# A change to a kernel

A Trainium2 kernel in raw Bass. Each change is traced through the code before it is run; then its result is given, and at the end why.

## The inputs

The reference program's inputs, by name, type and shape:

~~~text
x: float32 [2, 512, 128]
ctx_768: float32 [2, 154, 96]
mask_1x1xSxS2_bk0: bool [1, 1, 512, 154]
L0_xattn_ln_gamma: float32 [128]
L0_xattn_ln_beta: float32 [128]
L0_xattn_Wq: float32 [128, 1024]
L0_xattn_Wkv: float32 [96, 2048]
L0_xattn_Wo: float32 [1024, 128]
L0_xattn_bo: float32 [128]
L0_ffn_gate_w: float32 [8, 128]
L0_ffn_up_w: float32 [8, 128, 128]
L0_ffn_up_b: float32 [8, 128]
L0_ffn_down_w: float32 [8, 128, 128]
L0_ffn_down_b: float32 [8, 128]
L0_ffn_sh_up_w: float32 [128, 128]
L0_ffn_sh_up_b: float32 [128]
L0_ffn_sh_down_w: float32 [128, 128]
L0_ffn_sh_down_b: float32 [128]
L1_xattn_Wq: float32 [128, 512]
L1_xattn_Wk: float32 [96, 512]
L1_xattn_Wv: float32 [96, 512]
L1_xattn_Wo: float32 [512, 128]
L1_xattn_bo: float32 [128]
L1_ffn_Wq: float32 [128, 128]
L1_ffn_Wk: float32 [128, 128]
L1_ffn_Wv: float32 [128, 128]
L1_ffn_Wo: float32 [128, 128]
L1_ffn_g1: float32 [128]
L1_ffn_b1: float32 [128]
L1_ffn_g2: float32 [128]
L1_ffn_b2: float32 [128]
L1_ffn_Wg: float32 [128, 8]
L1_ffn_W1: float32 [8, 128, 64]
L1_ffn_W2: float32 [8, 64, 128]
~~~

## The kernel

This version passes the check below. Parts that the changes do not touch are left out, as marked.

~~~python
import struct
from contextlib import ExitStack
import concourse.bass as bass
from concourse import mybir
F32 = mybir.dt.float32
BF16 = mybir.dt.bfloat16
U32 = mybir.dt.uint32
ALU = mybir.AluOpType
ACT = mybir.ActivationFunctionType
AX = mybir.AxisListType
P = 128
EPS = 1e-5
# ... lines 13 to 15 left out
def build(nc, t, out):
    B, S, D = t["x"].shape
    _, T, C = t["ctx_768"].shape
    QT = S // P
# ... lines 20 to 25 left out
    E = t["L0_ffn_up_w"].shape[0]
# ... lines 27 to 38 left out
    with ctx:
        def sb(name, shape, dt=F32):
            return ctx.enter_context(nc.sbuf_tensor(name, shape, dt))
        def sem(name):
            return ctx.enter_context(nc.semaphore(name))
# ... lines 44 to 59 left out
        OT = late[:, 0:2 * S].rearrange("p (c s) -> p c s", s=S)
        xh = sb("xh", [P, B, QT, D])
        xT = sb("xT", [P, B, S])
        ident = sb("ident", [P, P])
        identb = sb("identb", [P, P], BF16)
        rows = sb("rows", [16, P])
        cols = sb("cols", [P, 16])
# ... lines 67 to 69 left out
        mv = sb("mv", [P, B, QT, 2])
        ve = sb("ve", [P, B, QT])
        rstd = sb("rstd", [P, B, QT])
# ... lines 73 to 85 left out
        xa = []
# ... lines 87 to 117 left out
        def hidden(n, b):
            if n == 0:
                return R1[:, (E + 1) * b:(E + 1) * (b + 1), :]
            return xa[1].space[:, E // 2 * S * b:E // 2 * S * (b + 1)].rearrange("p (c s) -> p c s", s=S)
# ... lines 122 to 129 left out
        gwr = sb("gwr", [E, D])
        gateT = sb("gateT", [P, E])
        dnb = sb("dnb", [E, D])
        Wg = sb("Wg", [P, E])
        W1 = sb("W1", [P, E, EH])
        W2 = sb("W2", [P, E // 2, D])
        lg = sb("lg", [P, B, QT, E])
        ex = sb("ex", [P, B, QT, E])
        g1 = sb("g1", [P, B, QT, 4])
        top = sb("top", [P, B, QT, 8])
        topi = sb("topi", [P, B, QT, 8], U32)
        topf = sb("topf", [P, B, QT, 8])
        iota = sb("iota", [P, E])
        iotai = sb("iotai", [P, E], mybir.dt.int32)
        oh = sb("oh", [P, B, QT, 2, E])
        comb = sb("comb", [P, B, QT, E])
        combT = xa[0].Wv[0:E, :].rearrange("p (b s) -> p b s", b=B)
        cr = sb("cr", [P, B, QT, E])
# ... lines 148 to 153 stand in the diff
        qkr = m.take(2 * S).rearrange("p (i s) -> p i s", i=2)
        stackq = [m.take(HS // 2 * S // 2, BF16).rearrange("p (c s) -> p c s", s=S) for _ in range(B)]
        stackk = [m.take(HS // 2 * S // 2, BF16).rearrange("p (c s) -> p c s", s=S) for _ in range(B)]
        TERMS = 6 * DS
        wide_v = QT * HS * STRIP
        m.used = xa[0].words - B * wide_v
        VS = [m.take(wide_v) for _ in range(B)]
# ... lines 161 to 168 left out
        pS = [ctx.enter_context(nc.psum_tensor(f"pS{i}", [P, 1024], F32)) for i in range(2)]
        pT = [ctx.enter_context(nc.psum_tensor(f"pT{i}", [P, 512], F32)) for i in range(2)]
        pC = [ctx.enter_context(nc.psum_tensor(f"pC{i}", [P, 512], F32)) for i in range(2)]
        BANK = {f"{r}{i}": b[i] for r, b in (("S", pS), ("T", pT), ("C", pC)) for i in range(2)}
        FULL = {n: sem(f"{n}_full") for n in BANK}
        FREE = {n: sem(f"{n}_free") for n in BANK}
        RING = {"S": ("S0", "S1"), "T": ("T0", "T1"), "C": ("C0", "C1"), "W": ("T0", "T1", "C1"), "A": ("C0",),
                "K": ("T0", "T1", "C0", "C1")}
        uses = {r: 0 for r in RING}
        turns = {n: 0 for n in BANK}
        at = {}
        W = {k: sem(f"ld_{k}") for k in ("x0", "x1", "ctx", "rows", "mask", "Wq0", "Wk0", "Wv0", "Wo0", "bo", "gate",
                                         "upw", "dnw", "Wq1", "Wk1", "Wv1", "Wo1", "Wg", "Ws", "W1", "W2")}
        ident_ready = sem("ident_ready")
        consts = sem("consts")
        ctx_ready = sem("ctx_ready")
        vt_pads = sem("vt_pads")
        exp_ready = sem("exp_ready")
        v_used = sem("v_used")
        p_ready = sem("p_ready")
        nm_ready = sem("nm_ready")
        stats_ready = sem("stats_ready")
        rstd_ready = sem("rstd_ready")
        xh_ready = sem("xh_ready")
        xb_ready = sem("xb_ready")
        mask_ready = sem("mask_ready")
        allow_ready = sem("allow_ready")
        mp_ready = sem("mp_ready")
        lg_ready = sem("lg_ready")
        ex_ready = sem("ex_ready")
        rounded = [sem("q_rounded"), sem("k_rounded")]
        thirds = [sem("q_thirds"), sem("k_thirds")]
        cparts_ready = sem("cparts_ready")
        kpads_ready = sem("kpads_ready")
        wqk_ready = sem("wqk_ready")
        vpads_ready = sem("vpads_ready")
        parked = [sem("q_parked"), sem("k_parked")]
        stacked = [sem("stacked_first"), sem("stacked_others")]
# ... lines 207 to 212 stand in the diff
        block = ctx.enter_context(nc.Block())
        units = [(b, g) for b in range(B) for g in range(HS // G4)]
        PARKS = (3, 4)
        STACK_LOADS = 4
        def filled(eng, key):
            bank, turn = at[key]
            eng.wait_ge(FULL[bank], turn + 1)
            return BANK[bank]
        def freed(key):
            return FREE[at[key][0]]
        def taken(eng, key):
            eng.wait_ge(freed(key), at[key][1] + 1)
# ... lines 225 to 229 left out
        def _(pe):
            mm = nc.tensor.matmul
            tr = nc.tensor.transpose
            def claim(ring, key):
                bank = RING[ring][uses[ring] % len(RING[ring])]
                assert key not in at, key
                at[key] = (bank, turns[bank])
                if turns[bank]:
                    pe.wait_ge(FREE[bank], turns[bank])
                uses[ring] += 1
                turns[bank] += 1
                return BANK[bank]
            def warm(ring, count):
                bank = RING[ring][uses[ring] % len(RING[ring])]
                if turns[bank]:
                    pe.wait_ge(FREE[bank], turns[bank])
                for _ in range(count):
                    mm(BANK[bank][:, 0:S].rearrange("p (q k) -> p q k", q=QT), identb[:, :],
                       identb[:, :].unsqueeze(1).broadcast_to([P, QT, P]), start=True, stop=True)
            def full(key):
                return FULL[at[key][0]]
            def xt(stage, b, ring="C"):
                pe.wait_ge(xh_ready, stage * B + b + 1)
# ... lines 253 to 255 left out
                last.then_inc(full(("xT", stage, b)), 1)
            def context():
                pe.wait_ge(ident_ready, 1)
                warm("K", 6)
                pe.wait_ge(W["ctx"], 32)
# ... lines 261 to 264 left out
                last.then_inc(full("ctxT"), 1)
            def columns():
                pe.wait_ge(W["rows"], 16 * 8)
                ps = claim("K", "cols")
                tr(ps[:, 0:15], rows[0:15, :], ident[0:15, 0:15]).then_inc(full("cols"), 1)
                pe.wait_ge(W["gate"], 16)
                ps = claim("K", "gateT")
                tr(ps[:, 0:E], gwr[:, :], ident[0:E, 0:E]).then_inc(full("gateT"), 1)
            def context_rows(a, what, cs, ring):
                n, w = a.n, {"k": a.Wk, "v": a.Wv}[what]
                if cs[0] == 0:
                    pe.wait_ge(W[f"W{what}{n}"], 16)
                    taken(pe, "ctxT")
                for c in cs:
                    ps = claim(ring, (what + "T", n, c))
                    mm(ps[:, 0:B * T].rearrange("p (b k) -> p b k", b=B), w[0:C, c * P:(c + 1) * P],
                       ctxT[:, :, :], start=True, stop=True).then_inc(full((what + "T", n, c)), 1)
            def folded_values(a, b, g):
                n = a.n
                if (b, g) == (0, 0):
                    pe.wait_ge(W[f"Wo{n}"], 16)
# ... lines 286 to 294 left out
                last.then_inc(full(("vo", n, b, g)), 1)
            def query(a, b, c, ring="T"):
                n = a.n
                if b == 0 and c == 0:
                    pe.wait_ge(W[f"Wq{n}"], 16)
# ... lines 300 to 302 left out
                mm(ps[:, :], a.Wq[:, c * P:(c + 1) * P], xT[:, b, :],
                   start=True, stop=True).then_inc(full(("q", n, b, c)), 1)
            def scores(a, t):
# ... lines 306 to 318 left out
                last.then_inc(full(("s", n, t)), 1)
            def turn(a, t):
# ... lines 321 to 325 left out
                last.then_inc(full(("pt", n, t)), 1)
            def turn_rests(a, row):
# ... lines 328 to 332 left out
                last.then_inc(full(("pr", n, row)), 1)
# ... lines 334 to 346 left out
            def values_rests(a, row):
# ... lines 348 to 354 left out
                last.then_inc(full(("o", n, row)), 1)
# ... lines 356 to 426 left out
            def gate(n, b, ring="C"):
                taken(pe, ("xT", 1 + 3 * n, b))
                if n == 0:
                    taken(pe, "gateT")
                else:
                    pe.wait_ge(W["Wg"], 16)
                ps = claim(ring, ("gate", n, b))
                for q in range(QT):
                    last = mm(ps[:, q * E:(q + 1) * E], xT[:, b, q * P:(q + 1) * P],
                              gateT[:, :] if n == 0 else Wg[:, :], start=True, stop=True)
                last.then_inc(full(("gate", n, b)), 1)
            def up0(b, k):
                if k == 0:
                    pe.wait_ge(W["upw"], 32)
# ... lines 441 to 443 left out
                last.then_inc(full(("up", 0, b, k)), 1)
            def up1(b, e):
                if e == 0:
                    pe.wait_ge(W["W1"], 16)
# ... lines 448 to 451 left out
                last.then_inc(full(("up", 1, b, e)), 1)
            def weight_rows(n, b, ring="C"):
# ... lines 454 to 458 left out
                last.then_inc(full(("cT", n, b)), 1)
                if n == 0:
# ... lines 461 to 463 left out
                    last.then_inc(full(("combT", b)), 1)
            def weights(n, b, e):
                taken(pe, ("cT", n, b))
                if (n, b, e) == (0, 0, 0):
                    pe.wait_ge(consts, 1)
                if n == 0:
                    ps = claim("T", ("cb", n, b, e))
                    last = mm(ps[:, :], selc[:, e, :], cT[:, b, :], start=True, stop=True)
                else:
                    ps = claim("S", ("cb", n, b, e))
                    for i in range(4):
                        last = mm(ps[EH * (i % 2):EH * (i % 2 + 1), S * (i // 2):S * (i // 2 + 1)],
                                  selc[:, 4 * e + i, 0:EH], cT[:, b, :], start=True, stop=True)
                last.then_inc(full(("cb", n, b, e)), 1)
            def downs(n, b, e, qs=range(QT)):
                first, last_e = (-2, E - 1) if n == 0 else (0, E // 2 - 1)
                if e == first and qs[0] == 0:
                    claim("S", ("dn", n, b))
                    pe.wait_ge(W["dnw"] if n == 0 else W["W2"], 48 if n == 0 else 16)
                ps = BANK[at[("dn", n, b)][0]]
                if e == -2:
                    taken(pe, ("combT", b))
                elif e == -1:
                    taken(pe, ("up", n, b, E // 2))
                elif n == 0:
                    taken(pe, ("cb", n, b, e))
                else:
                    taken(pe, ("cb", n, b, e // 2))
                for q in qs:
                    t_ = slice(q * P, (q + 1) * P)
                    if e == -2:
                        h, w = combT[:, b, t_], dnb[:, :]
                    else:
                        k = e % (E + 1) if n == 0 else e
                        h, w = hidden(n, b)[:, k, t_], dnw[:, k, :] if n == 0 else W2[:, k, :]
                    last = mm(ps[:, q * D:(q + 1) * D], h, w, start=(e == first and q == 0),
                              stop=(e == last_e), skip_group_check=True)
                if e == last_e and qs[-1] == QT - 1:
                    last.then_inc(full(("dn", n, b)), 1)
            def ffn0():
# ... lines 504 to 514 left out
                gate(0, 1)
# ... lines 516 to 518 left out
                weights(0, 0, 0)
                weights(0, 0, 1)
                for b in range(B):
                    downs(0, b, -2)
                    downs(0, b, -1)
                    for e in range(E):
                        downs(0, b, e)
                        if b == 0 and e == 3:
                            weight_rows(0, 1)
                        if e + 2 < E:
                            weights(0, b, e + 2)
                        elif b == 0:
                            weights(0, 1, e + 2 - E)
                        if b == 1 and e == 2:
                            xt(2, 0)
                        if b == 1 and e == 4:
                            query(xa[1], 0, 0, "C")
                            query(xa[1], 0, 1, "C")
                        if b == 1 and e == 5:
                            scores(xa[1], 0)
                            query(xa[1], 0, 2, "C")
                            query(xa[1], 0, 3, "C")
            def ffn1_first(u, kt):
# ... lines 542 to 547 stand in the diff
                    up1(0, 0)
                if (u, kt) == (0, 3):
                    up1(0, 1)
                if (u, kt) == (1, 1):
                    weight_rows(1, 0, "W")
                if u == 1 and kt >= 2:
# ... lines 554 to 573 stand in the diff
                pe.wait_ge(W["Ws"], 64)
                pe.wait_ge(wqk_ready, 2)
                taken(pe, ("xT", 3, b))
                ps = claim("S", ("qk", b))
                for i in range(2):
                    last = mm(ps[:, S * i:S * (i + 1)], Wqk[:, i, :], xT[:, b, :], start=True, stop=True)
                last.then_inc(full(("qk", b)), 1)
            def self_vs(b):
                ps = claim("T", ("vs", b))
                for q in range(QT):
                    last = mm(ps[:, q * D:(q + 1) * D], xT[:, b, q * P:(q + 1) * P], Ws[:, 2, :],
                              start=True, stop=True)
                last.then_inc(full(("vs", b)), 1)
            def self_attention():
                uu, G = units, HS // G4
                pairs = iter([(u, k) for u in range(len(uu)) for k in range(8)])
                def score_pair():
# ... lines 591 to 597 left out
                    ps = claim("S", ("ss", u, k))
# ... lines 599 to 602 left out
                    last.then_inc(full(("ss", u, k)), 1)
                def values(u, kt, pv):
# ... lines 605 to 609 left out
                    last.then_inc(full(("spv", u)) if kt == QT - 1 else p_used, 1)
                def maxima(u):
# ... lines 612 to 616 left out
                    last.then_inc(full(("smT", u)), 1)
                def back(u):
# ... lines 619 to 622 left out
                    last.then_inc(full(("sO", u)), 1)
                def row_outT(b):
# ... lines 625 to 628 left out
                    last.then_inc(full(("onT", b)), 1)
                def row_project(b):
# ... lines 631 to 635 left out
                    last.then_inc(full(("sproj", b)), 1)
# ... lines 637 to 649 left out
                for u in range(len(uu)):
# ... lines 651 to 654 left out
                    for kt in range(QT):
                        for j in range(G4):
                            c, r = (G4 * g + j) // 2, slice(64 * (j % 2), 64 * (j % 2) + TERMS + 2)
                            ps = claim("W", ("sst", u, kt, j))
                            mm(ps[:, :], stackk[b][r, c, kt * P:(kt + 1) * P], stackq[b][r, c, :],
                               start=True, stop=True).then_inc(full(("sst", u, kt, j)), 1)
# ... lines 661 to 666 left out
                            if j == 2 and kt == 1:
                                pv = claim("A", ("spv", u))
# ... lines 669 to 677 left out
                        if u < len(uu) - 1:
                            ffn1_first(u, kt)
                        else:
                            downs(1, 0, kt, (2, 3))
                    values(u, QT - 1, pv)
                back(len(uu) - 1)
                warm("W", 4)
# ... lines 685 to 691 stand in the diff
            columns()
            xt(0, 0, "K")
            context_rows(xa[0], "k", range(2, 4), "K")
            cross0()
            ffn0()
            cross1()
# ... lines 698 to 700 left out
        def _(act):
            A = nc.scalar
            cp = A.copy
            def xt(stage, b):
                ps = filled(act, ("xT", stage, b))
                if stage in (0, 3, 4):
                    c = {0: 0, 3: 2, 4: 4}[stage]
                    if (stage, b) == (0, 0):
                        taken(act, "cols")
                    A.activation(xT[:, b, :], ps[:, :], ACT.Identity, bias=cols[:, c + 1:c + 2],
                                 scale=cols[:, c:c + 1]).then_inc(freed(("xT", stage, b)), 1)
                else:
                    cp(xT[:, b, :], ps[:, :]).then_inc(freed(("xT", stage, b)), 1)
            def context_rows(a, what, cs):
                for c in cs:
                    ps = filled(act, (what + "T", a.n, c))
                    if what == "k":
                        last = cp(a.KT[:, c, :, :].rearrange("p b k -> p (b k)"), ps[:, 0:B * T])
# ... lines 719 to 723 left out
                    last.then_inc(freed((what + "T", a.n, c)), 1)
            def folded_values(a, b, g):
                ps = filled(act, ("vo", a.n, b, g))
                cp(a.VO[:, b, g, :, :].rearrange("p k d -> p (k d)"), ps[:, 0:(G4 + 1) * D])\
                    .then_inc(freed(("vo", a.n, b, g)), 1)
            def query(a, b, c):
                ps = filled(act, ("q", a.n, b, c))
                A.activation(a.QT[b][:, c, :], ps[:, :], ACT.Copy, scale=a.scale).then_inc(freed(("q", a.n, b, c)), 1)
            def self_round(b, k):
                for i in range(2):
# ... lines 734 to 740 left out
                    cp(qk[i][k], src).then_inc(rounded[i], 1)
            def self_vs(b):
                ps = filled(act, ("vs", b))
                act.wait_ge(vpads_ready, b + 1)
                cp(VS[b][:, :, :, 0:DS], ps[:, :].rearrange("p (q h d) -> p q h d", q=QT, h=HS))\
                    .then_inc(freed(("vs", b)), 1)
            def exponentials(a, t):
# ... lines 748 to 761 left out
                for j in range(G4):
                    c, m = 512 * (j % 2) + T * (j // 2), 2 * (j % 2) + j // 2
                    last = A.activation(prob[:, k % PSLOTS, j * T:(j + 1) * T], ps[:, c:c + T], ACT.Exp,
                                        bias=nm[:, k % 4, m:m + 1], accum_out=z[:, k % 4, j:j + 1])
                last.then_inc(freed(("s", n, t)), 1)
            def copy_turned(a, t):
# ... lines 768 to 771 left out
                cp(turned[:, k % 3, :], ps[:, :]).then_inc(freed(("pt", n, t)), 1)
# ... lines 773 to 823 left out
            def gate(n, b):
                act.wait_ge(lg_ready, B * n + b + 1)
                A.activation(ex[:, b, :, :], ex[:, b, :, :], ACT.Exp).then_inc(ex_ready, 1)
            def up0(b, k):
                ps = filled(act, ("up", 0, b, k))
                for i, e in enumerate(range(2 * k, min(2 * k + 2, E + 1))):
                    last = A.activation(hidden(0, b)[:, e, :], ps[:, S * i:S * (i + 1)], ACT.Silu,
                                        bias=cols[:, 6 + e:7 + e])
                last.then_inc(freed(("up", 0, b, k)), 1)
            def up1(b, e):
                ps = filled(act, ("up", 1, b, e))
                A.activation(hidden(1, b)[:, 2 * e:2 * e + 2, :].rearrange("p e s -> p (e s)"), ps[:, :],
                             ACT.Relu).then_inc(freed(("up", 1, b, e)), 1)
            def weight_rows(n, b):
                ps = filled(act, ("cT", n, b))
                cp(cT[:, b, :], ps[0:3 * E, 0:256].bitcast(BF16)).then_inc(freed(("cT", n, b)), 1)
                if n == 0:
                    ps = filled(act, ("combT", b))
                    cp(combT[:, b, :], ps[0:E, :]).then_inc(freed(("combT", b)), 1)
            def ffn0():
# ... lines 844 to 846 left out
                gate(0, 1)
# ... lines 848 to 851 left out
                A.activation(spare[:, :], mhalf[:, 0:1], ACT.Exp)
# ... lines 853 to 857 left out
            def ffn1_first(u, kt):
                u -= len(units) - 3
                if (u, kt) == (0, 0):
                    xt(4, 0)
                if (u, kt) == (0, 2):
                    up1(0, 0)
                if (u, kt) == (0, 3):
                    gate(1, 0)
                    up1(0, 1)
# ... lines 867 to 877 stand in the diff
                    ps = filled(act, ("smT", u))
                    if u >= 2:
                        act.wait_ge(mrow_ready, 16 * 4 * (u - 1))
                    cp(mT[:, u % 2, :], ps[0:8, 0:256].bitcast(BF16)).then_inc(freed(("smT", u)), 1)
                def back(u):
                    ps = filled(act, ("spv", u))
                    cp(OS[:, u % 2, :], ps[:, :]).then_inc(freed(("spv", u)), 1)
                def row_outT(b):
                    ps = filled(act, ("onT", b))
                    cp(OT[:, b, :], ps[:, :]).then_inc(freed(("onT", b)), 1)
# ... lines 888 to 892 left out
                for u in range(len(uu)):
# ... lines 894 to 896 left out
                    for kt in range(QT):
                        if u:
                            if kt < QT - 1:
                                act.wait_ge(p_used, 3 * (u - 1) + kt + 1)
                            else:
                                filled(act, ("spv", u - 1))
                        for j in range(G4):
                            ps = filled(act, ("sst", u, kt, j))
                            A.activation(PT[:, 4 * kt + j, :], ps[:, :], ACT.Exp, scale=SSCALE)\
                                .then_inc(freed(("sst", u, kt, j)), 1)
# ... lines 907 to 913 left out
            act.dma_start(ctxm[:, :, :], t["ctx_768"][:, 0:P, :].rearrange("b k c -> k b c")).then_inc(W["ctx"], 16)
            act.dma_start(ctxr[0:R, :, :], t["ctx_768"][:, P:T, :].rearrange("b k c -> k b c")).then_inc(W["ctx"], 16)
            act.dma_start(xa[0].Wk[0:C, :], t["L0_xattn_Wkv"][:, 0:H0 * DH]).then_inc(W["Wk0"], 16)
            act.dma_start(xa[0].Wq[:, :], t["L0_xattn_Wq"]).then_inc(W["Wq0"], 16)
            act.dma_start(xa[0].Wv[0:C, :], t["L0_xattn_Wkv"][:, H0 * DH:2 * H0 * DH]).then_inc(W["Wv0"], 16)
            ps = filled(act, "ctxT")
            cp(ctxT[:, :, :], ps[0:C, 0:B * T].rearrange("c (b k) -> c b k", b=B)).then_inc(freed("ctxT"), 1)
            context_rows(xa[0], "k", (0,))
            ps = filled(act, "cols")
            cp(cols[:, 0:15], ps[:, 0:15]).then_inc(freed("cols"), 1)
            ps = filled(act, "gateT")
            cp(gateT[:, :], ps[:, 0:E]).then_inc(freed("gateT"), 1)
# ... lines 926 to 933 left out
        def _(dve):
            V = nc.vector
            tt = V.tensor_tensor
            def seq(ins):
                link(dve, "dve", ins)
            def statistics(stage, b):
                src = y if stage == 4 else x
                if stage == 0:
                    dve.wait_ge(W[f"x{b}"], 16)
# ... lines 943 to 947 left out
                ins.then_inc(stats_ready, 1)
            def normalise(stage, b):
                src = y if stage == 4 else x
                dve.wait_ge(rstd_ready, B * stage + b + 1)
                r = r2 if stage == 0 else rstd
                for q in range(QT):
                    ins = V.tensor_scalar(xh[:, b, q, :], src[:, b, q, :], mv[:, b, q, 0:1], r[:, b, q:q + 1],
                                          ALU.subtract, ALU.mult)
                ins.then_inc(xh_ready, 1)
            def context_rows(a, what, cs):
                for c in cs:
# ... lines 959 to 967 left out
                    ins.then_inc(freed((what + "T", a.n, c)), 1)
            def folded_values(a, b, g):
                ps = filled(dve, ("vo", a.n, b, g))
                V.tensor_copy(a.VO[:, b, g, :, :].rearrange("p k d -> p (k d)"), ps[:, 0:(G4 + 1) * D])\
                    .then_inc(freed(("vo", a.n, b, g)), 1)
            def query(a, b, c):
                ps = filled(dve, ("q", a.n, b, c))
                V.tensor_scalar(a.QT[b][:, c, :], ps[:, :], a.scale, None, ALU.mult)\
                    .then_inc(freed(("q", a.n, b, c)), 1)
            def self_rest(b):
# ... lines 978 to 981 left out
                last.then_inc(freed(("qk", b)), 1)
# ... lines 983 to 990 left out
            def maxima(a, t):
                n, k = a.n, a.t0 + t
                ps = filled(dve, ("s", n, t))
                if n == 0:
# ... lines 995 to 1004 left out
                    ins.then_inc(freed(("s", n, t)), 1)
                    return
                V.tensor_reduce(nm[:, k % 4, :], ps[:, :].rearrange("p (i k) -> p i k", i=2)[:, :, 0:2 * T].rearrange(
                    "p i (j k) -> p i j k", j=2), AX.X, ALU.max, negate=True).then_inc(nm_ready, 1)
            def divide(a, t):
# ... lines 1010 to 1016 left out
                tt(o, o, rz[:, k % 4, :].unsqueeze(2).broadcast_to([P, G4, T]), ALU.mult).then_inc(p_ready, 1)
            def copy_rests(a, row):
                n = a.n
                ps = filled(dve, ("pr", n, row))
                V.tensor_copy(rests[0:REST, (a.r0 + row) % 2, 0:a.G * P], ps[0:REST, 0:a.G * P])\
                    .then_inc(freed(("pr", n, row)), 1)
            def row_sum(a, row):
                n, b, q = a.n, row // QT, row % QT
                if q == 0:
                    dve.wait_ge(xb_ready, B * 2 * n + b + 1)
                ps = filled(dve, ("o", n, row))
                tt(x[:, b, q, :], ps[:, 0:D], x[:, b, q, :], ALU.add).then_inc(freed(("o", n, row)), 1)
# ... lines 1029 to 1031 left out
                if q == QT - 1:
                    ins.then_inc(stats_ready, 1)
# ... lines 1034 to 1093 left out
            def logits(n, b):
                l = lg[:, b, :, :]
                ps = filled(dve, ("gate", n, b))
                V.tensor_copy(l.rearrange("p q e -> p (q e)"), ps[:, 0:QT * E]).then_inc(freed(("gate", n, b)), 1)
                taken(dve, ("gate", n, b))
                seq(V.tensor_reduce(g1[:, b, :, 0], l, AX.X, ALU.max))
                tt(ex[:, b, :, :], l, g1[:, b, :, 0:1].broadcast_to([P, QT, E]), ALU.subtract).then_inc(lg_ready, 1)
            def gate(n, b):
                e_, z = ex[:, b, :, :], g1[:, b, :, 1:2]
                wide = [P, QT, E]
                dve.wait_ge(ex_ready, B * n + b + 1)
                if n == 0:
                    seq(V.tensor_reduce(g1[:, b, :, 1], e_, AX.X, ALU.add))
                    seq(V.reciprocal(g1[:, b, :, 1], g1[:, b, :, 1]))
                    seq(tt(e_, e_, z.broadcast_to(wide), ALU.mult))
                    ranked = ex
                else:
                    ranked = lg
                for q in range(QT):
                    seq(V.max(top[:, b, q, :], ranked[:, b, q, :]))
                    seq(V.max_index(topi[:, b, q, :], top[:, b, q, :], ranked[:, b, q, :]))
                seq(V.tensor_copy(topf[:, b, :, :], topi[:, b, :, :]))
                if n == 0 and b == 0:
                    dve.wait_ge(consts, 1)
                for k in range(2):
                    ins = tt(oh[:, b, :, k, :], iota[:, :].unsqueeze(1).broadcast_to(wide),
                             topf[:, b, :, k:k + 1].broadcast_to(wide), ALU.is_equal)
                    seq(ins)
                seq(tt(oh[:, b, :, 0, :], oh[:, b, :, 0, :], oh[:, b, :, 1, :], ALU.add))
                c = comb[:, b, :, :]
                seq(tt(c, e_, oh[:, b, :, 0, :], ALU.mult))
                seq(V.tensor_reduce(g1[:, b, :, 2], c, AX.X, ALU.add))
                if n == 0:
                    seq(V.tensor_scalar(g1[:, b, :, 2], g1[:, b, :, 2], 1e-20, None, ALU.add))
                seq(V.reciprocal(g1[:, b, :, 3], g1[:, b, :, 2]))
                ins = tt(c, c, g1[:, b, :, 3:4].broadcast_to(wide), ALU.mult)
                seq(ins)
                p1, p2, p3 = (cparts[:, b, :, k, :] for k in range(3))
                r = cr[:, b, :, :]
                seq(V.tensor_copy(p1, c))
                seq(tt(r, c, p1, ALU.subtract))
                seq(V.tensor_copy(p2, r))
                tt(p3, r, p2, ALU.subtract).then_inc(cparts_ready, 1)
            def weights(n, b, e):
                ps = filled(dve, ("cb", n, b, e))
                if e == 0:
                    ups = E // 2 + 1 if n == 0 else 2
                    taken(dve, ("up", n, b, ups - 1))
                    taken(dve, ("up", n, b, ups - 2))
                h = hidden(n, b)[:, e, :] if n == 0 else \
                    hidden(n, b)[:, 2 * e:2 * e + 2, :].rearrange("p e s -> p (e s)")
                tt(h, h, ps[:, :], ALU.mult).then_inc(freed(("cb", n, b, e)), 1)
            def downs(n, b):
                dve.wait_ge(xb_ready, B * (1 + 2 * n) + b + 1)
                ps = filled(dve, ("dn", n, b))
                row = x[:, b, :, :].rearrange("p q d -> p (q d)")
                tt(row, row, ps[:, 0:S], ALU.add).then_inc(freed(("dn", n, b)), 1)
            def ffn0():
                context_rows(xa[1], "k", range(4))
                normalise(1, 1)
# ... lines 1154 to 1157 left out
                logits(0, 1)
                gate(0, 0)
                gate(0, 1)
                for e in range(2 * E):
                    weights(0, e // E, e % E)
                    if e == E + 1:
                        downs(0, 0)
                        taken(dve, ("dn", 0, 0))
                        statistics(2, 0)
                    if e == E + 2:
                        normalise(2, 0)
                maxima(xa[1], 0)
                query(xa[1], 0, 3)
                downs(0, 1)
            def ffn1_first(u, kt):
                u -= len(units) - 3
                if (u, kt) == (0, 1):
                    logits(1, 0)
                if (u, kt) == (0, 3):
# ... lines 1177 to 1190 stand in the diff
                def maxima(count):
                    for _ in range(count):
                        u, k = next(pairs, (None, None))
                        if u is None:
                            return
                        ps = filled(dve, ("ss", u, k))
                        j = 2 * (k % 2)
                        V.tensor_reduce(mx[:, u % 2, k // 2, j:j + 2], ps[:, :].rearrange("p (i k) -> p i k", i=2),
                                        AX.X, ALU.max).then_inc(freed(("ss", u, k)), 1)
                def back(u):
                    b, g = uu[u]
                    ps = filled(dve, ("sO", u))
                    v = ps[:, :].rearrange("p (q j d) -> p q j d", q=QT, j=G4)
                    z = zs[:, u % 2, :, :]
                    seq(V.reciprocal(z, v[:, :, :, DS]))
                    tt(On[:, :, G4 * g:G4 * (g + 1), :], v[:, :, :, 0:DS],
                       z.unsqueeze(3).broadcast_to([P, QT, G4, DS]), ALU.mult).then_inc(freed(("sO", u)), 1)
                def row_project(b):
                    ps = filled(dve, ("sproj", b))
                    dve.wait_ge(y_ready, b + 1)
                    row = y[:, b, :, :].rearrange("p q d -> p (q d)")
                    tt(row, ps[:, 0:S], row, ALU.add).then_inc(freed(("sproj", b)), 1)
                    taken(dve, ("sproj", b))
# ... lines 1214 to 1219 left out
                for u in range(len(uu)):
                    b, g = uu[u]
                    for kt in range(QT):
                        maxima(1)
                        if kt == 0 and u:
                            back(u - 1)
                        maxima(1)
                        if u and g == 0 and kt == 2:
                            row_project(b - 1)
                        if u and g == 0 and kt == 3:
                            normalise(4, b - 1)
# ... lines 1231 to 1237 stand in the diff
            clear(0, 2)
            statistics(0, 0)
            clear(2, 3)
            normalise(0, 0)
            clear(3, 4)
            context_rows(xa[0], "k", (1,))
            dve.wait_ge(W["mask"], 16)
            V.tensor_scalar(maskb[:, :, :].rearrange("p q k -> p (q k)"),
                            masku[:, :, :].rearrange("p q k -> p (q k)"), -BLOCKED, BLOCKED, ALU.mult, ALU.add)\
# ... lines 1247 to 1255 left out
        def _(pool):
            G = nc.gpsimd
            def seq(ins):
                link(pool, "pool", ins)
            for m in (ident, identb):
                seq(G.memset(m[:, :], 0.0))
            seq(G.affine_select(out=identb[:, :], in_=identb[:, :], compare_op=ALU.not_equal, fill=1.0, base=0,
                                pattern=[[-1, P]], channel_multiplier=1))
            G.affine_select(out=ident[:, :], in_=ident[:, :], compare_op=ALU.not_equal, fill=1.0, base=0,
# ... lines 1265 to 1269 left out
            def norm(stage, b):
                pool.wait_ge(stats_ready, B * stage + b + 1)
                half = mhalf[:, 0:QT]
                if stage in TWICE:
                    seq(G.tensor_scalar(v2[:, b, :], mv[:, b, :, 1], 1.0 + EPS, EPS * EPS, ALU.mult, ALU.add))
                    ins = G.tensor_tensor(r2[:, b, :], v2[:, b, :], half, ALU.pow)
                else:
                    seq(G.tensor_scalar(ve[:, b, :], mv[:, b, :, 1], EPS, None, ALU.add))
                    ins = G.tensor_tensor(rstd[:, b, :], ve[:, b, :], half, ALU.pow)
                ins.then_inc(rstd_ready, 1)
            def add_bias(stage, b):
                pool.wait_ge(xh_ready, B * stage + b + 1)
                if stage == 0 and b == 0:
                    pool.wait_ge(W["bo"], 48)
# ... lines 1284 to 1287 left out
                G.tensor_tensor(o, o, bo[:, stage, :].unsqueeze(1).broadcast_to([P, QT, D]), ALU.add)\
                    .then_inc(xb_ready, 1)
# ... lines 1290 to 1300 left out
            pool.wait_ge(rstd_ready, 1)
            norm(0, 1)
            pool.wait_ge(rstd_ready, B)
            add_bias(0, 0)
            add_bias(0, 1)
            pool.wait_ge(xb_ready, B)
            expert_selections()
            pool.wait_ge(W["Ws"], 64)
# ... lines 1309 to 1319 left out
            pool.wait_ge(xb_ready, 3 * B)
# ... lines 1321 to 1323 left out
            for b in range(B):
                seq(G.memset(VS[b][:, :, :, DS:STRIP], 0.0))
                G.memset(VS[b][:, :, :, DS:DS + 1], 1.0).then_inc(vpads_ready, 1)
                pool.wait_ge(vpads_ready, b + 1)
            for b in range(B):
                r = slice(32, 64)
                seq(G.memset(stackk[b][r, :, :].bitcast(F32), MINUS_ONES))
# ... lines 1331 to 1333 left out
            def parts(u):
                taken(pool, ("ss", u, 7))
                m, r = mx[:, u % 2, :, :], mr[:, u % 2, :, :]
                hi, lo = (mparts[:, u % 2, :, a, :] for a in range(2))
                seq(G.tensor_copy(hi, m))
                seq(G.tensor_tensor(r, m, hi, ALU.subtract))
                G.tensor_copy(lo, r).then_inc(mp_ready, 1)
            def normalise_twice(b):
                norm(3, b)
                pool.wait_ge(rstd_ready, 3 * B + b + 1)
                for r, dst, ready in ((r2, xh, xh_ready), (rstd, y, y_ready)):
                    if r is rstd:
                        seq(G.tensor_scalar(ve[:, b, :], mv[:, b, :, 1], EPS, None, ALU.add))
                        seq(G.tensor_tensor(rstd[:, b, :], ve[:, b, :], mhalf[:, 0:QT], ALU.pow))
                    for q in range(QT):
                        ins = G.tensor_scalar(dst[:, b, q, :], x[:, b, q, :], mv[:, b, q, 0:1], r[:, b, q:q + 1],
                                              ALU.subtract, ALU.mult)
# ... lines 1351 to 1361 stand in the diff
        def _(sp):
            def load(dst, src, name):
                sp.dma_start(dst, src).then_inc(W[name], 16)
            def row(v):
                return v.rearrange("(a d) -> a d", a=1)
            load(x[:, 0, :, :], t["x"][0].rearrange("(q p) d -> p q d", p=P), "x0")
            for i, k in enumerate(("L0_xattn_ln_gamma", "L0_xattn_ln_beta", "L1_ffn_g1", "L1_ffn_b1",
# ... lines 1369 to 1374 left out
            load(gwr[:, :], t["L0_ffn_gate_w"], "gate")
# ... lines 1376 to 1379 left out
            load(xa[1].Wk[0:C, :], t["L1_xattn_Wk"], "Wk1")
            load(xa[1].Wv[0:C, :], t["L1_xattn_Wv"], "Wv1")
# ... lines 1382 to 1392 left out
            def fill_stacks(b):
                for i, j, to in ((0, 0, slice(0, 3)), (1, 0, slice(0, 4, 3)), (1, 0, slice(5, 6)), (0, 1, slice(3, 5)),
                                 (1, 1, slice(1, 5, 3)), (0, 2, slice(5, 6)), (1, 2, slice(2, 3))):
                    sp.wait_ge(rounded[i] if j < 2 else thirds[i], (2 * b + j if j < 2 else b) + 1)
                    dst = scratch[b, i, to].rearrange("r p s -> p r s")
                    src = qk[i][j].unsqueeze(1).broadcast_to([P, dst.shape[1], S])
                    sp.dma_start(dst, src).then_inc(parked[i], 16)
                for k, cs in enumerate((slice(0, 2), slice(2, HS // 2))):
                    for i in range(2):
                        if k == 0:
                            sp.wait_ge(parked[i], 16 * PARKS[i] * (b + 1))
                            if i == 1:
                                sp.wait_ge(kpads_ready, b + 1)
                        for par in range(2):
# ... lines 1407 to 1409 left out
                            sp.dma_start(dst, src[:, cs, :]).then_inc(stacked[k], 16)
            def fill_maxima(u):
                b, g = units[u]
                taken(sp, ("smT", u))
                for part in range(2):
                    for pair in range(2):
                        m0 = G4 * part + 2 * pair
                        sp.dma_start(stackq[b][48 + part:P:64, 2 * g + pair, :], mT[m0:m0 + 2, u % 2, :])\
                            .then_inc(mrow_ready, 16)
            fill_stacks(0)
            fill_maxima(0)
# ... lines 1421 to 1430 stand in the diff
        "L0_ffn_sh_down_b", "L1_xattn_Wq", "L1_xattn_Wk", "L1_xattn_Wv", "L1_xattn_Wo", "L1_xattn_bo",
        "L1_ffn_Wq", "L1_ffn_Wk", "L1_ffn_Wv", "L1_ffn_Wo", "L1_ffn_g1", "L1_ffn_b1", "L1_ffn_g2", "L1_ffn_b2",
        "L1_ffn_Wg", "L1_ffn_W1", "L1_ffn_W2"]
def kernel(**inputs):
    import numpy as _np
    import concourse.bacc as _bacc
    from concourse import mybir as _mybir
# ... lines 1438 to 1450 left out
~~~

## The check

Each version is built for the chip and then run in the instruction-level simulator with its race detector on. The run must end, and the outputs must be finite and agree with the reference within bounds. A version can fail by a data race, a semaphore race, a deadlock, NaN or inf, wrong values, a read of memory that it has not written, or a refusal by the build. The simulator fills memory that was never written with NaN and refuses most reads of bytes that still belong to an earlier tile. The race detector takes semaphore waits and drains, with what follows from them, as order. Queue order serves between TensorE's matmuls and transposes, except in the row-tile case below; on another engine it does not order a compute instruction's write after an earlier compute instruction's read, whatever the distance. It also counts as data races, when nothing orders them, two engines on one PSUM bank and 32-partition quadrant, reads included; two matmuls from different row tiles of one tiling mode into one bank and quadrant; and two Pool instructions in which different Q7 cores both read or both write the same 16 partitions, the cores being counted from each operand's start partition. A wait on an engine's compute instruction covers its earlier compute instructions. Most reads of SBUF or PSUM bytes last written under another tensor's name are refused, padding included.

## Change 1, to the kernel above

~~~diff
--- before.py
+++ after.py
@@ -148,6 +148,12 @@
         cparts = sb("cparts", [P, B, QT, 3, E], BF16)
         selc = xa[0].Wk[0:3 * E, S:2 * S].bitcast(BF16).rearrange("p (e k) -> p e k", k=P)
         Ws = sb("Ws", [P, 4, D])
+        ones, beta = (xa[1].Wv[:, P * i:P * (i + 1)] for i in range(2))
+        gated = xa[1].Wv[:, 2 * P:2 * P + E]
+        shifts = xa[1].Wv[:, 2 * P + E:2 * P + 3 * E]
+        nmean = xa[1].Wv[:, 3 * P:3 * P + QT]
+        nmr = xa[1].Wv[:, 3 * P + QT:3 * P + 2 * QT]
+        meant = xa[1].Wv[:, 3 * P + 2 * QT:3 * P + 2 * QT + QT * E].rearrange("p (q e) -> p q e", q=QT)
         m = Room(xa[0].space)
         y = m.take(B * QT * D).rearrange("p (b q d) -> p b q d", b=B, q=QT)
         qk = [[m.take(S // 2, BF16) for _ in range(3)] for _ in range(2)]
@@ -207,6 +213,11 @@
         y_ready = sem("y_ready")
         mrow_ready = sem("mrow_ready")
         p_used = sem("p_used")
+        gated_ready = sem("gated_ready")
+        nmr_ready = sem("nmr_ready")
+        h_ready = sem("h_ready")
+        dn_half = sem("dn_half")
+        x_half = sem("x_half")
         stored = sem("stored")
         chain = {e: sem(f"{e}_chain") for e in ("dve", "act", "pool")}
         links = dict.fromkeys(chain, 0)
@@ -542,6 +553,11 @@
                 u -= len(units) - 3
                 if (u, kt) == (0, 0):
                     xt(4, 0, "W")
+                if (u, kt) == (2, 0):
+                    pe.wait_ge(gated_ready, 1)
+                    ps = claim("W", "shifts")
+                    mm(ps[:, 0:E], ones, gated, start=True, stop=True)
+                    mm(ps[:, E:2 * E], beta, Wg[:, :], start=True, stop=True).then_inc(full("shifts"), 1)
                 if (u, kt) == (0, 1):
                     gate(1, 0, "S")
                 if (u, kt) == (0, 2):
@@ -554,20 +570,40 @@
                     weights(1, 0, kt - 2)
                 if u == 2:
                     downs(1, 0, kt, (0, 1))
+            def last_downs(e, qs):
+                if e == 0:
+                    claim("S", ("dn", 1, 1))
+                ps = BANK[at[("dn", 1, 1)][0]]
+                pe.wait_ge(h_ready, e + 1)
+                for q in qs:
+                    c = 512 * (q // 2) + D * (q % 2)
+                    last = mm(ps[:, c:c + D], hidden(1, 1)[:, e, q * P:(q + 1) * P], W2[:, e, :],
+                              start=(e == 0 and q % 2 == 0), stop=(e == E // 2 - 1), skip_group_check=True)
+                return last
             def ffn1_last():
+                taken(pe, ("sproj", 1))
+                ps = claim("C", ("yT", 1))
+                for q in range(QT):
+                    last = tr(ps[:, q * P:(q + 1) * P], y[:, 1, q, :], ident[:, :])
+                last.then_inc(full(("yT", 1)), 1)
+                taken(pe, ("yT", 1))
+                ps = claim("C", ("gate", 1, 1))
+                for q in range(QT):
+                    last = mm(ps[:, q * E:(q + 1) * E], OT[:, 0, q * P:(q + 1) * P], gated, start=True, stop=True)
+                last.then_inc(full(("gate", 1, 1)), 1)
+                warm("A", 6)
                 xt(4, 1)
-                warm("C", 4)
-                gate(1, 1)
+                taken(pe, ("xT", 4, 1))
                 for e in range(2):
                     up1(1, e)
-                warm("C", 8)
                 weight_rows(1, 1)
                 warm("C", 3)
                 for e in range(2):
                     weights(1, 1, e)
-                warm("C", 5)
-                for e in range(E // 2):
-                    downs(1, 1, e)
+                for e in range(E // 2 - 1):
+                    last_downs(e, range(QT))
+                last_downs(E // 2 - 1, (0, 1)).then_inc(dn_half, 1)
+                last_downs(E // 2 - 1, (2, 3)).then_inc(full(("dn", 1, 1)), 1)
             def self_xt(b):
                 xt(3, b, "T")
             def self_qk(b):
@@ -685,7 +721,7 @@
                 row_outT(B - 1)
                 warm("W", 4)
                 row_project(B - 1)
-                warm("C", 20)
+                warm("C", 3)
             context()
             warm("C", 6)
             context_rows(xa[0], "k", range(0, 2), "K")
@@ -867,11 +903,21 @@
                 if (u, kt) == (1, 1):
                     weight_rows(1, 0)
             def ffn1_last():
+                ps = filled(act, ("yT", 1))
+                cp(OT[:, 0, :], ps[:, :]).then_inc(freed(("yT", 1)), 1)
+                act.wait_ge(nmr_ready, 1)
+                for q in range(QT):
+                    last = A.activation(xh[:, 1, q, :], y[:, 1, q, :], ACT.Identity, bias=nmr[:, q:q + 1],
+                                        scale=rstd[:, 1, q:q + 1])
+                last.then_inc(xh_ready, 1)
+                gate(1, 1)
                 xt(4, 1)
-                gate(1, 1)
                 for e in range(2):
                     up1(1, e)
                 weight_rows(1, 1)
+                taken(act, ("dn", 1, 1))
+                act.dma_start(out[1].rearrange("(q p) d -> p q d", p=P)[:, 2:4, :], x[:, 1, 2:4, :])\
+                    .then_inc(stored, 16)
             def self_attention():
                 uu, G = units, HS // G4
                 def maxima(u):
@@ -1177,14 +1223,40 @@
                     gate(1, 0)
                 if u == 1 and kt >= 2:
                     weights(1, 0, kt - 2)
+                if (u, kt) == (2, 1):
+                    V.tensor_copy(shifts, filled(dve, "shifts")[:, 0:2 * E]).then_inc(freed("shifts"), 1)
+                    taken(dve, "shifts")
                 if (u, kt) == (2, 3):
                     downs(1, 0)
             def ffn1_last():
-                logits(1, 1)
+                dve.wait_ge(stats_ready, B * 5)
+                wide, l = [P, QT, E], lg[:, 1, :, :]
+                seq(tt(meant, mv[:, 1, :, 0:1].broadcast_to(wide),
+                       shifts[:, 0:E].unsqueeze(1).broadcast_to(wide), ALU.mult))
+                ps = filled(dve, ("gate", 1, 1))
+                tt(l, ps[:, 0:QT * E].rearrange("p (q e) -> p q e", q=QT), meant, ALU.subtract)\
+                    .then_inc(freed(("gate", 1, 1)), 1)
+                taken(dve, ("gate", 1, 1))
+                dve.wait_ge(rstd_ready, B * 5)
+                seq(tt(l, l, rstd[:, 1, :].unsqueeze(2).broadcast_to(wide), ALU.mult))
+                seq(tt(l, l, shifts[:, E:2 * E].unsqueeze(1).broadcast_to(wide), ALU.add))
+                seq(V.tensor_reduce(g1[:, 1, :, 0], l, AX.X, ALU.max))
+                tt(ex[:, 1, :, :], l, g1[:, 1, :, 0:1].broadcast_to(wide), ALU.subtract).then_inc(lg_ready, 1)
                 gate(1, 1)
                 for e in range(2):
-                    weights(1, 1, e)
-                downs(1, 1)
+                    ps = filled(dve, ("cb", 1, 1, e))
+                    taken(dve, ("up", 1, 1, e))
+                    for i in range(2):
+                        h = hidden(1, 1)[:, 2 * e + i, :]
+                        tt(h, h, ps[:, S * i:S * (i + 1)], ALU.mult).then_inc(h_ready, 1)
+                dve.wait_ge(xb_ready, B * 4)
+                ps = BANK[at[("dn", 1, 1)][0]]
+                dve.wait_ge(dn_half, 1)
+                o = x[:, 1, 0:2, :].rearrange("p q d -> p (q d)")
+                tt(o, o, ps[:, 0:2 * D], ALU.add).then_inc(x_half, 1)
+                filled(dve, ("dn", 1, 1))
+                o = x[:, 1, 2:4, :].rearrange("p q d -> p (q d)")
+                tt(o, o, ps[:, 512:512 + 2 * D], ALU.add).then_inc(freed(("dn", 1, 1)), 1)
             def self_attention():
                 uu, G = units, HS // G4
                 pairs = iter([(u, k) for u in range(len(uu)) for k in range(8)])
@@ -1231,7 +1303,6 @@
                         ffn1_first(u, kt)
                 back(len(uu) - 1)
                 row_project(B - 1)
-                normalise(4, B - 1)
             quarter = B * xa[0].G * BLOCK // 4
             def clear(i, j):
                 V.memset(vt_all[:, quarter * i:quarter * j], 0.0).then_inc(vt_pads, 1)
@@ -1351,11 +1422,23 @@
                     ins.then_inc(ready, 1)
             normalise_twice(0)
             normalise_twice(1)
+            pool.wait_ge(W["Wg"], 16)
+            seq(G.memset(ones, 1.0))
+            seq(G.tensor_scalar(beta, ones, cols[:, 5:6], None, ALU.mult))
+            G.tensor_scalar(gated, Wg[:, :], cols[:, 4:5], None, ALU.mult).then_inc(gated_ready, 1)
+            pool.wait_ge(gated_ready, 1)
             per = len(units) // B
             for b in range(B):
                 for u in range(b * per + 2 * b, min((b + 1) * per + 2, B * per)):
                     parts(u)
+                if b:
+                    pool.wait_ge(stats_ready, B * 5)
+                    seq(G.tensor_scalar(nmean, mv[:, 1, :, 0], -1.0, None, ALU.mult))
                 norm(4, b)
+                if b:
+                    pool.wait_ge(rstd_ready, B * 5)
+                    G.tensor_tensor(nmr, nmean, rstd[:, 1, :], ALU.mult).then_inc(nmr_ready, 1)
+                    pool.wait_ge(nmr_ready, 1)
                 pool.wait_ge(xh_ready, B * 4 + b + 1)
                 G.tensor_tensor(x[:, b, :, :], x[:, b, :, :], y[:, b, :, :], ALU.add).then_inc(xb_ready, 1)
         @block.sync
@@ -1421,10 +1504,11 @@
             fill_stacks(1)
             for u in range(1, len(units)):
                 fill_maxima(u)
-            for b in range(B):
-                taken(sp, ("dn", 1, b))
-                sp.dma_start(out[b].rearrange("(q p) d -> p q d", p=P), x[:, b, :, :]).then_inc(stored, 16)
-            sp.wait_ge(stored, 16 * B)
+            taken(sp, ("dn", 1, 0))
+            sp.dma_start(out[0].rearrange("(q p) d -> p q d", p=P), x[:, 0, :, :]).then_inc(stored, 16)
+            sp.wait_ge(x_half, 1)
+            sp.dma_start(out[1].rearrange("(q p) d -> p q d", p=P)[:, 0:2, :], x[:, 1, 0:2, :]).then_inc(stored, 16)
+            sp.wait_ge(stored, 16 * 3)
 _INS = ["x", "ctx_768", "mask_1x1xSxS2_bk0", "L0_xattn_ln_gamma", "L0_xattn_ln_beta", "L0_xattn_Wq",
         "L0_xattn_Wkv", "L0_xattn_Wo", "L0_xattn_bo", "L0_ffn_gate_w", "L0_ffn_up_w", "L0_ffn_up_b",
         "L0_ffn_down_w", "L0_ffn_down_b", "L0_ffn_sh_up_w", "L0_ffn_sh_up_b", "L0_ffn_sh_down_w",
~~~

### Trace

1. Hunks in order.
   - Names `ones`, `beta`, `gated`, `shifts`, `nmean`, `nmr`, `meant` become slices of `xa[1].Wv`.
   - Five semaphores are added: `gated_ready`, `nmr_ready`, `h_ready`, `dn_half`, `x_half`.
   - PE `ffn1_first` claims ring W for "shifts" at (2, 0).
   - PE gains `last_downs`, and its `ffn1_last` is rewritten: `("yT", 1)`, a gate taken from `OT[:, 0]`, split downs.
   - The warm count before the tail goes from 20 to 3.
   - ACT `ffn1_last` copies `yT`, writes `xh[:, 1]`, and issues an output DMA.
   - DVE copies `shifts`, and its `ffn1_last` is rewritten: logits from raw y, the hidden products split in four, the final sum split in two. `normalise(4, B - 1)` goes.
   - Pool prepares `beta` and `gated`, and later `nmean` and `nmr`.
   - SP stores out[0] and half of out[1].

2. Sizes. `ps[:, :]` of a 512-wide T bank holds a row of S, so S = 512 and QT = 4. `ps[:, q*D:(q+1)*D]` summed as `ps[:, 0:S]` gives D = 128. B = 2, since `xh_ready` and the stage counts use `b` in 0 and 1, as do keys such as `("dn", 1, 1)`. In FFN 1 one "cb" covers two hidden chunks and two of them serve an item (`for e in range(2)`), so E // 2 = 4 and E = 8. The last slice, `meant`, ends at 384 + 8 + 32 = 424 columns. The placing of `xa[1].Wv` against `hidden(1, b)` in `xa[1].space` is in left-out lines.

3. Who writes the new names? Pool does `G.memset(ones, 1.0)`, then beta and gated, with `seq` between dependent ones; `gated_ready` rises to 1 and PE waits for 1. `shifts` is written by DVE from PSUM, then `taken(dve, "shifts")`. `nmean` is chained by `seq`, and `nmr` raises `nmr_ready`, which ACT awaits. Each has a writer before its first reader.

4. Does `xh_ready` now meet mixed increments? DVE's stage (4, 0) makes 9. ACT's last activation makes 10, after `nmr_ready`. Pool raises that only in its b = 1 trip, and its b = 0 trip has already passed `pool.wait_ge(xh_ready, B * 4 + b + 1)` = 9. So 9 precedes 10. ACT overwrites `xh[:, 1]` after having consumed `("xT", 3, 1)`, whose transposes read it.

5. Is `y[:, 1]` complete for the PE transposes? `taken(pe, ("sproj", 1))` waits for DVE's sum into y. ACT reads y after `nmr_ready`, which follows `stats_ready` 10. Statistics of stage 4 stand in left-out lines; ten increments fit five stages of two.

6. OT: ACT writes `OT[:, 0]` after `filled(act, ("yT", 1))`. The earlier PE reads of OT for item 0 stand ahead on the PE queue, and a wait on a PE instruction covers those. PE reads it after `taken(pe, ("yT", 1))`. Closed.

7. The removed `gate(1, 1)` on PE carried `taken(pe, ("xT", 4, 1))`; the new line restates it before `up1`. `warm("A", 6)` waits for C0's outstanding frees. A gate or yT use there is freed by ACT or DVE without needing later PE work.

8. The split accumulator: `c = 512 * (q // 2) + D * (q % 2)` gives 0, 128, 512, 640. That is two 2 KiB banks of one `pS` tensor. `start` is set for q = 0 and q = 2 only. The Trainium skill's PSUM page says a first matmul clears the bits of its whole bank, so q = 1 and q = 3 overwrite on clear bits. DVE's read of columns 0–255 and PE's writes at 512–767 lie in different banks, so that overlap is clean.

9. `h_ready`: DVE increments once per (e, i), four in all. PE waits for 1, 2, 3, 4 as `last_downs` runs e = 0..3. These counts match.

10. Which semaphore frees the "cb" banks of item 1? The old DVE line was `weights(1, 1, e)`, whose single product ended in `.then_inc(freed(("cb", n, b, e)), 1)`. The replacement ends in `.then_inc(h_ready, 1)` for both i. No line in the new `ffn1_last` increments `freed(("cb", 1, 1, e))`. DVE was the reader of that bank, and PE's `weights` only fills it.

11. Does anything need that free? On PE, `weights(1, 1, 0)` and `weights(1, 1, 1)` do `claim("S", ("cb", n, b, e))`. Ring S is ("S0", "S1"), so they take the two banks in turn. The next ring S use is `claim("S", ("dn", 1, 1))` in `last_downs(0, ...)`, because nothing between `weights(1, 1, 1)` and it claims S. It lands on the bank of `("cb", 1, 1, 0)`.

12. Values: let that cb take turn k. Its claim waited for FREE ≥ k and left `turns[bank]` = k + 1. The dn claim then executes `pe.wait_ge(FREE[bank], turns[bank])`, that is FREE ≥ k + 1. Each claim is matched by one free, so FREE rests at k. `warm` changes neither `turns` nor FREE, and no printed line supplies a spare increment.

13. Could a later increment help? DVE's last one for an S bank is `freed(("dn", 1, 1))`, after `dve.wait_ge(dn_half, 1)`. `dn_half` comes from PE's `last_downs(3, (0, 1))`, which is behind the stuck claim. PE waits for DVE and DVE waits for PE. ACT stops at `taken(act, ("dn", 1, 1))`, SP at `x_half`.

14. Remaining places. `xb_ready` B * 4 = 8 equals the former wait of B * 3 + 2. `stored` is raised by SP twice and ACT once, 48 = 16 * 3. The shifts bank on ring W is freed by DVE at (2, 1); the exact order of score pairs there is in left-out lines, and nothing printed shows a stall.

15. Weighing: the missing free of `("cb", 1, 1, 0)` stops PE on every schedule. A possible overlap of the `Wv` slices with hidden data cannot be settled from the printed lines, so it is only a weaker risk. The forecast is a hang at the claim of `("dn", 1, 1)`.

Verdict before the run: it deadlocks (chance of passing: 4 in 100).

### Result

The version deadlocked.

~~~text
DeadlockException: Deadlock detected!
simulate(): machine quiescent with 7 timeline(s) still parked — deadlock:
  Core 0: DVE waits for PE, PE waits for DVE.
  Core 0: DVE is stuck at I-4612 (TensorTensor, kernel.py:1256): dn_half (Sem168) is 0 and must be >= 1. PE I-2504 (Matmult, kernel.py:580) would add 1, but comes 14 instructions after I-2487, where PE is stuck.
  Core 0: PE is stuck at I-2487 (EventSemaphore, just before kernel.py:580): S0_free (Sem106) is 74 and must be >= 75. DVE I-4614 (TensorTensor, kernel.py:1259) would add 1, but comes 1 instruction after I-4612, where DVE is stuck.
  Core 0: ACT is stuck at I-3425 (DMACopy, kernel.py:919): S0_free (Sem106) is 74 and must be >= 76. DVE I-4614 (TensorTensor, kernel.py:1259) would add 1, but comes 1 instruction after I-4612, where DVE is stuck. What has yet to be added would bring it only to 75.
  Core 0: PL is stuck at I-4977 (EventSemaphore, just after kernel.py:1443): barrier_Pool_Activation_PE_DVE_SP_gather (Sem96) is 0 and must be >= 4. ACT I-4968 (Drain, just after kernel.py:919) would add 1, but comes 2 instructions after I-3425, where ACT is stuck; 3 more instructions would add to it.
  Core 0: SP is stuck at I-4961 (DMACopy, kernel.py:1510): x_half (Sem169) is 0 and must be >= 1. DVE I-4612 (TensorTensor, kernel.py:1256) would add 1, but DVE is stuck at it.
~~~

## Trying a fix

Steps 10 to 12 found it: S0_free is 74, and PE's wait at the claim of `("dn", 1, 1)` needs 75, because neither product frees `("cb", 1, 1, 0)`. DVE at `dn_half` closes the circle. The second product of each `e` must raise the bank's free, and PE's odd chunks can wait on it.

~~~diff
--- before.py
+++ after.py
@@ -575,5 +575,8 @@
                     claim("S", ("dn", 1, 1))
                 ps = BANK[at[("dn", 1, 1)][0]]
-                pe.wait_ge(h_ready, e + 1)
+                if e % 2:
+                    taken(pe, ("cb", 1, 1, e // 2))
+                else:
+                    pe.wait_ge(h_ready, e // 2 + 1)
                 for q in qs:
                     c = 512 * (q // 2) + D * (q % 2)
@@ -1249,5 +1252,6 @@
                     for i in range(2):
                         h = hidden(1, 1)[:, 2 * e + i, :]
-                        tt(h, h, ps[:, S * i:S * (i + 1)], ALU.mult).then_inc(h_ready, 1)
+                        tt(h, h, ps[:, S * i:S * (i + 1)], ALU.mult)\
+                            .then_inc(freed(("cb", 1, 1, e)) if i else h_ready, 1)
                 dve.wait_ge(xb_ready, B * 4)
                 ps = BANK[at[("dn", 1, 1)][0]]
~~~

S0_free reaches 75 after both reads of the first "cb" bank, so the claim passes, and the final sum brings it to the 76 that ACT awaits. `h_ready` now ends at 2, matching the waits for chunks 0 and 2; chunks 1 and 3 wait on the frees. The remaining risk is a fault hidden behind the deadlock, such as `Wv` slices overlapping hidden data or a race in the split tail. That risk is smaller than the case for passing. Chance of passing: 85 in 100.

The patched version passed the check.

The run confirms the repaired free and the split waits in the simulator; the patched version was not run on a chip. The patch cures the fault and keeps the split products and sums. For e = 0 the claim already waits for the second product, so `h_ready` 1 holds nothing back and chunk 0 gains no overlap with that product. Chunk 2 keeps its early start. No hunk was tested alone.

## Why change 1 failed

The rule that decides the case is in `claim`: a bank's next claim waits for as many frees as the bank has had turns, so each use owes one increment of FREE. Before the change, `weights(1, 1, e)` on DVE paid it with its one product. The free belongs on the second product, because the bank pair is read by both. A chip would hang as well; the Trainium skill's page on debugging hangs lists unsatisfiable semaphore waits as a cause (not run).

The trace in hindsight. The forecast was right. Steps 10 to 13 decided it and hold: the missing free, the bank that the claim lands on, the count one short, and the cycle through `dn_half`. The message shows ACT and SP parked where step 13 put them.

Step 5 leaned on left-out lines for the stage 4 statistics, step 6 for which PE instructions read OT, and step 14 for the order around the shifts bank. The `Wv` placement of step 2 was left open. The patched version leaves the `Wv` slices as they were and passed, so they did not trip the check.

To carry over. When a consumer is rewritten to signal a new semaphore, list the increments of the line it replaces, and check that every claimed PSUM bank still gets its free before the ring comes round to it.
